# A change to a kernel

A Trainium2 kernel in raw Bass. Each change is traced through the code before it is run; then its result is given, and at the end why.

## The inputs

From the reference program:

~~~python
kernel_name = 'mk_xattn_seq_d1_seqx_r2_13e2b8'
_drawn_inputs = setup_inputs
def setup_inputs(seed: int=0):
    np.random.seed(seed)
    _w = jnp.asarray
    def _rec_inputs():
        import jax
        import jax.numpy as jnp
        _rk = jax.random.key(seed)
        x = -0.0002928 + 1 * jax.random.normal(jax.random.fold_in(_rk, 1), (8, 1024, 512), jnp.float32)
        _lenS = 1024 - jax.random.randint(jax.random.fold_in(_rk, 7), (8,), 0, max(1, 1024 // 4) + 1, jnp.int32)
        _lenS2 = 64 - jax.random.randint(jax.random.fold_in(_rk, 8), (8,), 0, max(1, 64 // 4) + 1, jnp.int32)
        _ctx_1024P = jax.random.normal(jax.random.fold_in(_rk, 11), (8, 16, 512), jnp.float32)
        _ctx_1024c = jax.random.dirichlet(jax.random.fold_in(_rk, 511), 0.3 * jnp.ones((16,), jnp.float32), (8, 64))
        _ctx_1024t = jnp.einsum('bsk,bkd->bsd', _ctx_1024c, _ctx_1024P)
        _ctx_1024t = _ctx_1024t * jax.lax.rsqrt(jnp.mean(jnp.square(_ctx_1024t)) + 1e-12) * 0.953939
        ctx_1024 = -1.39393e-06 + 0.999914 * (_ctx_1024t + 0.3 * jax.random.normal(jax.random.fold_in(_rk, 611), (8, 64, 512), jnp.float32))
        return (x, ctx_1024)
    x, ctx_1024 = _rec_inputs()
    def _L0_xattn_setup():
        import jax, jax.numpy as jnp
        import numpy as np
        D_MODEL = 512
        NUM_HEADS = 16
        D_K = D_MODEL // NUM_HEADS
        LN_EPS = 1e-05
        key = jax.random.key(seed)
        ks = jax.random.split(key, 9)
        B, S = (2, 1024)
        scale = 1.0 / np.sqrt(D_MODEL)
        return {'query': jax.random.normal(ks[0], (B, S, D_MODEL), jnp.float32), 'key': jax.random.normal(ks[1], (B, S, D_MODEL), jnp.float32), 'value': jax.random.normal(ks[2], (B, S, D_MODEL), jnp.float32), 'w_q': jax.random.normal(ks[3], (D_MODEL, D_MODEL), jnp.float32) * scale, 'w_k': jax.random.normal(ks[4], (D_MODEL, D_MODEL), jnp.float32) * scale, 'w_v': jax.random.normal(ks[5], (D_MODEL, D_MODEL), jnp.float32) * scale, 'w_o': jax.random.normal(ks[6], (D_MODEL, D_MODEL), jnp.float32) * scale, 'b_o': jnp.zeros((D_MODEL,), jnp.float32), 'ln_gamma': jnp.ones((D_MODEL,), jnp.float32), 'ln_beta': jnp.zeros((D_MODEL,), jnp.float32)}
    _L0_xattn_all = _L0_xattn_setup()
    _L0_xattn_in = {k: v for k, v in _L0_xattn_all.items() if k in ('w_q', 'w_k', 'w_v', 'w_o', 'b_o', 'ln_gamma', 'ln_beta')}
    del _L0_xattn_all
    return {'x': x, 'ctx_1024': ctx_1024, 'L0_xattn_w_q': _L0_xattn_in['w_q'], 'L0_xattn_w_k': _L0_xattn_in['w_k'], 'L0_xattn_w_v': _L0_xattn_in['w_v'], 'L0_xattn_w_o': _L0_xattn_in['w_o'], 'L0_xattn_b_o': _L0_xattn_in['b_o'], 'L0_xattn_ln_gamma': _L0_xattn_in['ln_gamma'], 'L0_xattn_ln_beta': _L0_xattn_in['ln_beta']}
def setup_inputs(seed=0):
    import zlib
    import numpy as np
    out = dict(_drawn_inputs(seed))
    spreads = {'L0_xattn_b_o': (0.0, 0.1),
     'L0_xattn_ln_gamma': (1.0, 0.2),
     'L0_xattn_ln_beta': (0.0, 0.1)}
    factors = {}
    for name, (base, spread) in spreads.items():
        noise = np.random.default_rng([zlib.crc32(name.encode()), seed]).standard_normal(out[name].shape)
        drawn = base * np.exp(spread * noise) if base else spread * noise
        out[name] = jnp.asarray(drawn.astype(out[name].dtype))
    for name, factor in factors.items():
        out[name] = (out[name] * factor).astype(out[name].dtype)
    return out
~~~

## The kernel

This version passes the check below.

~~~python
from contextlib import ExitStack
import concourse.bass as bass
from concourse import mybir
def cross_attention_kernel(nc, xT, x, ctxT, wqT, wkT, wvT, woT, b_o, gamma, beta, out):
    fp32, fp32r = mybir.dt.float32, mybir.dt.float32r
    ALU, ACT, AX = mybir.AluOpType, mybir.ActivationFunctionType, mybir.AxisListType
    P = 128
    DM, ROWS = xT.shape
    CTX_ROWS = ctxT.shape[1]
    BATCHES, HEADS = 8, 16
    KEYS = CTX_ROWS // BATCHES
    DK = DM // HEADS
    KT = DM // P
    CHUNK = 512
    CHUNKS = ROWS // CHUNK
    G = KT
    SLOTS = CHUNKS * G
    TILES = ROWS // P
    PER_BATCH = SLOTS // BATCHES
    OUT_LAG = 7
    SPLIT_AHEAD = 5
    BY_VECTOR = (57, 58, 62, 63)
    WARM = 10
    SCALE = float(DK) ** -0.5
    EPS = 1e-5
    assert CHUNKS == 2 * BATCHES and 2 * KEYS == P and KT * P == DM and TILES == SLOTS and DK == 32
    def wait(eng, sem, value):
        if value > 0:
            eng.wait_ge(sem, value)
    xT_v = xT.rearrange("(k p) n -> k p n", p=P)
    ctxT_v, wqT_v, wkT_v, wvT_v, woT_v = (
        a.rearrange("(k p) n -> k p n", p=P) for a in (ctxT, wqT, wkT, wvT, woT))
    with ExitStack() as ctx:
        def sb(name, shape, dt, stack=ctx):
            return stack.enter_context(nc.sbuf_tensor(name, shape, dt))
        def sem(name):
            return ctx.enter_context(nc.semaphore(name))
        def tiled(names, dt, stack=ctx):
            return [sb(name, [P, KT, DM], dt, stack) for name in names]
        with ExitStack() as raw:
            wq_raw, wo_raw, wv_raw = tiled(("wq_raw", "wo_raw", "wv_raw"), fp32, raw)
        wq_lo, wo_lo = tiled(("wq_lo", "wo_lo"), fp32r)
        with ExitStack() as first:
            wv_lo, wv_hi = tiled(("wv_lo", "wv_hi"), fp32r, first)
        z, y = (sb(n, [P, 4, DM], fp32) for n in ("z", "y"))
        wq_hi, wo_hi = tiled(("wq_hi", "wo_hi"), fp32r)
        keys_hi, keys_lo = (sb(n, [P, BATCHES, G, KEYS], fp32r) for n in ("keys_hi", "keys_lo"))
        values = sb("values", [P, BATCHES, G, 2, DK], fp32)
        ones = sb("ones", [P, DK], fp32)
        kbd_hi, kbd_lo = sb("kbd_hi", [P, 2, G, P], fp32r), sb("kbd_lo", [P, 2, G, P], fp32r)
        gamma_row, beta_row, bias_row = (sb(n, [P, DM], fp32) for n in ("gamma_row", "beta_row", "bias_row"))
        signs = sb("signs", [P, 2, KEYS], fp32)
        select = sb("select", [P, P], fp32r)
        xT_raw = sb("xT_raw", [P, KT, CHUNK], fp32)
        x_hi, x_lo = sb("x_hi", [P, 2, KT, CHUNK], fp32r), sb("x_lo", [P, 2, KT, CHUNK], fp32r)
        q_hi, q_lo = sb("q_hi", [P, 2, CHUNK], fp32r), sb("q_lo", [P, 2, CHUNK], fp32r)
        turned = sb("turned", [P, 2 * CHUNK], fp32)
        max_rows = sb("max_rows", [P, 2, CHUNK], fp32r)
        probs = sb("probs", [P, 2, 2, CHUNK], fp32)
        inverse, c_raw = sb("inverse", [P, CHUNK], fp32), sb("c_raw", [P, CHUNK], fp32)
        x_raw = sb("x_raw", [P, 8, DM], fp32)
        with ExitStack() as raw:
            wk_raw, _, ctx_raw = tiled(("wk_raw", "wk_hi_place", "ctx_raw"), fp32, raw)
        with ExitStack() as first:
            wk_lo, wk_hi, ctx_lo, ctx_hi = tiled(("wk_lo", "wk_hi", "ctx_lo", "ctx_hi"), fp32r, first)
        c_hi, c_lo = [None, None], [None, None]
        for odd in range(2):
            c_hi[odd] = sb(f"c_hi{odd}", [P, G, CHUNK], fp32r)
            c_lo[odd] = sb(f"c_lo{odd}", [P, G, CHUNK], fp32r)
        half_max = sb("half_max", [P, 2, 32], fp32)
        max_hl, max_turned = sb("max_hl", [P, 3, 32], fp32r), sb("max_turned", [P, 2, 32], fp32)
        stats = sb("stats", [P, 8, 6], fp32)
        mean_var = sb("mean_var", [P, 8, 2], fp32)
        log_var, rstd, shift = (sb(n, [P, 8], fp32) for n in ("log_var", "rstd", "shift"))
        eps_column = sb("eps_column", [P, 1], fp32)
        def ps(name, banks):
            return ctx.enter_context(nc.psum_tensor(name, [P, banks, 512], fp32))
        ps_s, ps_c, ps_q, ps_o = ps("ps_s", 4), ps("ps_c", 2), ps("ps_q", 1), ps("ps_o", 1)
        def out_bank(i):
            if i >= TILES - 2:
                return ps_s[:, i % 2, :]
            return (ps_q if i >= TILES - OUT_LAG and i % 2 else ps_o)[:, 0, :]
        def by_scalar(i):
            return i - sum(d < i for d in BY_VECTOR)
        ctx_loaded, wk_loaded, wv_loaded, wq_loaded = (
            [sem(f"{n}_loaded{k}") for k in range(KT)] for n in ("ctx", "wk", "wv", "wq"))
        wo_loaded, bias_loaded, gains_loaded = sem("wo_loaded"), sem("bias_loaded"), sem("gains_loaded")
        xT_loaded = [sem(f"xT_loaded{k}") for k in range(KT)]
        x_loaded = [sem(f"x_loaded{s}") for s in range(8)]
        x_biased = sem("x_biased")
        y_stored = [sem(f"y_stored{s}") for s in range(4)]
        keys_zeroed, consts_done, ones_done = sem("keys_zeroed"), sem("consts_done"), sem("ones_done")
        select_filled = sem("select_filled")
        first_keys_hi_done, first_keys_lo_done = sem("first_keys_hi_done"), sem("first_keys_lo_done")
        keys_product, keys_hi_done, keys_lo_done = sem("keys_product"), sem("keys_hi_done"), sem("keys_lo_done")
        values_product, even_values_done, odd_values_done = (
            sem("values_product"), sem("even_values_done"), sem("odd_values_done"))
        kbd_filled = [sem(f"kbd_filled{s}") for s in range(2)]
        ctx_hi_done, wk_hi_done, wq_hi_done, wv_hi_done, wo_hi_done = (
            sem(f"{n}_hi_done") for n in ("ctx", "wk", "wq", "wv", "wo"))
        ctx_lo_done, wk_lo_done, wq_lo_done, wv_lo_done, wo_lo_done = (
            sem(f"{n}_lo_done") for n in ("ctx", "wk", "wq", "wv", "wo"))
        x_hi_done, x_lo_done = sem("x_hi_done"), sem("x_lo_done")
        q_product, q_hi_done, q_lo_done = sem("q_product"), sem("q_hi_done"), sem("q_lo_done")
        scores_done, turned_done, half_max_done = sem("scores_done"), sem("turned_done"), sem("half_max_done")
        upper_max_done, row_max_done, max_hi_done = sem("upper_max_done"), sem("row_max_done"), sem("max_hi_done")
        max_lo_done, max_turned_done = sem("max_lo_done"), sem("max_turned_done")
        max_rows_filled = [sem(f"max_rows_filled{s}") for s in range(2)]
        first_halves_done = sem("first_halves_done")
        shifted_done, exp_done = sem("shifted_done"), sem("exp_done")
        c_product, log_sum_done, inverse_done, c_raw_done = (
            sem(n) for n in ("c_product", "log_sum_done", "inverse_done", "c_raw_done"))
        c_hi_done, c_lo_done = sem("c_hi_done"), sem("c_lo_done")
        o_product, z_done, stats_done, mean_var_done = (
            sem(n) for n in ("o_product", "z_done", "stats_done", "mean_var_done"))
        log_var_done, rstd_done, shift_done, normed_done, scaled_done, y_done = (
            sem(n) for n in ("log_var_done", "rstd_done", "shift_done", "normed_done", "scaled_done", "y_done"))
        last_scaled_done, last_y_done = sem("last_scaled_done"), sem("last_y_done")
        mean_negated_done = sem("mean_negated_done")
        def key_blocks(t, s, j):
            return t[DK * j:DK * (j + 1), s, :, KEYS * (j % 2):KEYS * (j % 2 + 1)]
        def fill_keys(queue, b, part, j):
            t, bd = ((keys_hi, kbd_hi), (keys_lo, kbd_lo))[part]
            queue.dma_start(key_blocks(bd, b % 2, j).bitcast(fp32), t[DK * j:DK * (j + 1), b, :, :].bitcast(fp32)
                            ).then_inc(kbd_filled[b % 2], 16)
        def projected_values(parity, head):
            return ps_o[KEYS * parity:KEYS * (parity + 1), 0, :].rearrange(
                "k (g p h d) -> k g p h d", g=G, p=2, h=2)[:, :, :, head, :]
        block = ctx.enter_context(nc.Block())
        @block.sync
        def _(sp):
            def load(raw, k, src, loaded):
                sp.dma_start(raw[:, k, :], src[k, :, :]).then_inc(loaded[k], 16)
            def load_xT(u):
                sp.dma_start(xT_raw[:, u % KT, :], xT_v[u % KT, :, CHUNK * (u // KT):CHUNK * (u // KT + 1)]
                             ).then_inc(xT_loaded[u % KT], 16)
            for k in range(KT):
                load(ctx_raw, k, ctxT_v, ctx_loaded)
                load(wk_raw, k, wkT_v, wk_loaded)
            for k in range(KT):
                load(wq_raw, k, wqT_v, wq_loaded)
            for u in range(KT):
                load_xT(u)
            for k in range(KT):
                load(wv_raw, k, wvT_v, wv_loaded)
            sp.wait_ge(consts_done, 1)
            for pair in range(2):
                for part in range(2):
                    for head in range(2):
                        row = 64 * pair + 8 * part + 4 * head + pair
                        sp.dma_start(select[row:row + 1, KEYS * head:KEYS * (head + 1)].bitcast(fp32),
                                     signs[0:1, part, :]).then_inc(select_filled, 16)
            for u in range(KT, SPLIT_AHEAD + 3):
                sp.wait_ge(x_lo_done, u - KT + 1)
                load_xT(u)
            def load_x(i):
                wait(sp, z_done, i - 7)
                sp.dma_start(x_raw[:, i % 8, :], x[P * i:P * (i + 1), :]).then_inc(x_loaded[i % 8], 16)
            def fill_max_rows(n):
                sp.wait_ge(max_turned_done, n + 1)
                wait(sp, shifted_done, n - 1)
                for pair in range(2):
                    for part in range(2):
                        row = 64 * pair + 8 * part
                        sp.dma_start(max_rows[row:row + 8, n % 2, :].bitcast(fp32).rearrange("p (b j) -> p b j", j=32),
                                     max_turned[:, part, :]).then_inc(max_rows_filled[n % 2], 16)
            def load_ahead(t):
                u = t + SPLIT_AHEAD + 3
                if u < SLOTS:
                    sp.wait_ge(x_lo_done, u - KT + 1)
                    load_xT(u)
            def next_keys(t):
                b, r = t // PER_BATCH + 1, t % PER_BATCH
                if b < BATCHES and r < 4:
                    if r == 0:
                        wait(sp, scores_done, t)
                    for f in (2 * r, 2 * r + 1):
                        fill_keys(sp, b, f // 4, f % 4)
            def store(i):
                if i in BY_VECTOR:
                    sp.wait_ge(last_y_done, BY_VECTOR.index(i) + 1)
                else:
                    sp.wait_ge(y_done, by_scalar(i) + 1)
                sp.dma_start(out[P * i:P * (i + 1), :], y[:, i % 4, :]).then_inc(y_stored[i % 4], 16)
            for quadrant, head in enumerate((0, 2, 1, 3)):
                sp.dma_start(wo_raw[DK * quadrant:DK * (quadrant + 1), :, :],
                             woT.rearrange("(k h d) n -> h d k n", k=KT, h=4)[head, :, :, :]).then_inc(wo_loaded, 16)
            sp.dma_start(bias_row[:, :], b_o.partition_broadcast(P)).then_inc(bias_loaded, 16)
            for row, src in ((gamma_row, gamma), (beta_row, beta)):
                sp.dma_start(row[:, :], src.partition_broadcast(P)).then_inc(gains_loaded, 16)
            for i in range(4):
                load_x(i)
            sp.wait_ge(keys_zeroed, 2)
            sp.wait_ge(keys_lo_done, G)
            for t in range(OUT_LAG):
                fill_max_rows(t)
                load_ahead(t)
                if 2 <= t <= 5:
                    load_x(t + 2)
                next_keys(t)
            load_ahead(OUT_LAG)
            for t in range(OUT_LAG + 1, SLOTS):
                load_x(t)
                load_ahead(t)
                if t >= OUT_LAG + 2:
                    store(t - OUT_LAG - 2)
                fill_max_rows(t - 1)
                next_keys(t)
            fill_max_rows(SLOTS - 1)
            for i in (55, 57, 56, 58, 59, 60, 62, 61, 63):
                store(i)
            for s in range(4):
                sp.wait_ge(y_stored[s], 16 * TILES // 4)
        @block.tensor
        def _(pe):
            def three_passes(dst, pairs, first=True, last=True):
                passes = [p for (l_hi, l_lo), (r_hi, r_lo) in pairs
                          for p in ((l_lo, r_hi), (l_hi, r_lo), (l_hi, r_hi))]
                for n, (lhs, rhs) in enumerate(passes):
                    mm = nc.tensor.matmul(dst, lhs, rhs, start=(first and n == 0),
                                          stop=(last and n == len(passes) - 1))
                return mm
            pe.wait_ge(keys_zeroed, 1)
            for _ in range(WARM):
                nc.tensor.matmul(ps_c[:, 0, :], kbd_hi[:, 0, 0, :], kbd_hi[:, 0, :, :], start=True, stop=True)
            for k in range(KT):
                pe.wait_ge(ctx_lo_done, k + 1)
                pe.wait_ge(wk_lo_done, k + 1)
                for g in range(G):
                    dims = slice(g * P, (g + 1) * P)
                    mm = three_passes(ps_s[:, g, :], [((wk_hi[:, k, dims], wk_lo[:, k, dims]),
                                                       (ctx_hi[:, k, :], ctx_lo[:, k, :]))],
                                      first=(k == 0), last=(k == KT - 1))
                    if k == KT - 1:
                        mm.then_inc(keys_product, 1)
            def project_queries(n):
                c, g = divmod(n, G)
                wait(pe, q_lo_done, n)
                if g == 0 and c > 0:
                    pe.wait_ge(x_lo_done, KT * (c + 1))
                for k in range(KT):
                    if n == 0:
                        pe.wait_ge(x_lo_done, k + 1)
                        pe.wait_ge(wq_lo_done, k + 1)
                    mm = three_passes(ps_q[:, 0, :], [
                        ((wq_hi[:, k, g * P:(g + 1) * P], wq_lo[:, k, g * P:(g + 1) * P]),
                         (x_hi[:, c % 2, k, :], x_lo[:, c % 2, k, :]))], first=(k == 0), last=(k == KT - 1))
                mm.then_inc(q_product, 1)
            def project_values(b2, ks):
                if ks[0] == 0:
                    wait(pe, even_values_done, 2 * b2)
                    wait(pe, odd_values_done, 2 * b2)
                keys = slice(b2 * P, (b2 + 1) * P)
                for k in ks:
                    if b2 == 0:
                        pe.wait_ge(wv_lo_done, k + 1)
                    mm = three_passes(ps_o[:, 0, :], [((ctx_hi[:, k, keys], ctx_lo[:, k, keys]),
                                                       (wv_hi[:, k, :], wv_lo[:, k, :]))],
                                      first=(k == 0), last=(k == KT - 1))
                if ks[-1] == KT - 1:
                    mm.then_inc(values_product, 1)
            def score(n):
                b, g, s = n // PER_BATCH, n % G, n % 2
                wait(pe, q_lo_done, n + 1)
                if n == 0:
                    pe.wait_ge(first_keys_hi_done, 4)
                    pe.wait_ge(first_keys_lo_done, 4)
                elif n % PER_BATCH == 0:
                    pe.wait_ge(kbd_filled[b % 2], 16 * 8 * ((b + 1) // 2))
                wait(pe, exp_done, n - 1)
                for step, (lhs, rhs) in enumerate(((kbd_lo, q_hi), (kbd_hi, q_lo), (kbd_hi, q_hi))):
                    for pair in range(2):
                        rows = slice(64 * pair, 64 * (pair + 1))
                        mm = nc.tensor.matmul(ps_s[:, 2 * s + pair, :], lhs[rows, b % 2, g, :], rhs[rows, s, :],
                                              start=(step == 0), stop=(step == 2))
                mm.then_inc(scores_done, 1)
            def subtract_max(n):
                if n == 0:
                    pe.wait_ge(select_filled, 16 * 8)
                pe.wait_ge(max_rows_filled[n % 2], 64 * (n // 2 + 1))
                for pair in range(2):
                    rows = slice(64 * pair, 64 * (pair + 1))
                    mm = nc.tensor.matmul(ps_s[:, 2 * (n % 2) + pair, :], select[rows, :], max_rows[rows, n % 2, :],
                                          start=False, stop=True, skip_group_check=True)
                mm.then_inc(shifted_done, 1)
            def combine_values(n):
                b, g = n // PER_BATCH, n % G
                pe.wait_ge(exp_done, n + 1)
                wait(pe, c_raw_done, n)
                if n == 0:
                    pe.wait_ge(ones_done, 1)
                if n % PER_BATCH == 0:
                    pe.wait_ge(odd_values_done if b % 2 else even_values_done, 2 * (b // 2 + 1))
                for what in range(2):
                    for pair in range(2):
                        for head in range(2):
                            rows, col = slice(64 * head, 64 * (head + 1)), 64 * (what ^ head) + 32 * pair
                            mm = nc.tensor.matmul(ps_c[col:col + DK, head, :],
                                                  ones[rows, :] if what else values[rows, b, g, pair, :],
                                                  probs[rows, n % 2, pair, :], start=True, stop=True)
                mm.then_inc(c_product, 1)
            def project_output(i, ks=range(KT)):
                c, t = divmod(i, G)
                rows = slice(t * P, (t + 1) * P)
                if ks[0] == 0:
                    if i == TILES - OUT_LAG:
                        pe.wait_ge(q_lo_done, SLOTS)
                    elif i >= TILES - 2:
                        pe.wait_ge(exp_done, SLOTS - 1)
                    elif i < TILES - OUT_LAG:
                        pe.wait_ge(z_done, i)
                    else:
                        pe.wait_ge(z_done, i - 1)
                for k in ks:
                    pe.wait_ge(c_lo_done, G * c + k + 1)
                    mm = three_passes(out_bank(i), [((c_hi[c % 2][:, k, rows], c_lo[c % 2][:, k, rows]),
                                                     (wo_hi[:, k, :], wo_lo[:, k, :]))],
                                      first=(k == 0), last=(k == KT - 1))
                if k == KT - 1:
                    mm.then_inc(o_product, 1)
            def project_both(n, i, second):
                qc, g = divmod(n, G)
                oc, t = divmod(i, G)
                lower, upper = slice(0, 64), slice(64, 128)
                dims, tile = slice(g * P, (g + 1) * P), slice(t * P, (t + 1) * P)
                w, x_ = (wq_hi, wq_lo), (x_hi, x_lo)
                cx, wo = (c_hi[oc % 2], c_lo[oc % 2]), (wo_hi, wo_lo)
                def query(half, k, step):
                    l, r = ((1, 0), (0, 1), (0, 0))[step]
                    return nc.tensor.matmul(ps_q[:, 0, :], w[l][half, k, dims], x_[r][half, qc % 2, k, :],
                                            start=(half is lower and k == 0 and step == 0),
                                            stop=(half is upper and k == KT - 1 and step == 2))
                def output(half, k, step):
                    l, r = ((1, 0), (0, 1), (0, 0))[step]
                    return nc.tensor.matmul(ps_o[:, 0, :], cx[l][half, k, tile], wo[r][half, k, :],
                                            start=(half is upper and k == 0 and step == 0),
                                            stop=(half is lower and k == KT - 1 and step == 2))
                if not second:
                    if i == 0:
                        pe.wait_ge(wo_lo_done, KT)
                        pe.wait_ge(even_values_done, 2 * KT)
                        pe.wait_ge(odd_values_done, 2 * KT)
                    wait(pe, z_done, i)
                    wait(pe, q_lo_done, n)
                    for k in range(KT):
                        if t == 0:
                            pe.wait_ge(c_lo_done, G * oc + k + 1)
                        if g == 0:
                            pe.wait_ge(x_lo_done, KT * qc + k + 1)
                        for step in range(3):
                            query(lower, k, step)
                            mm = output(upper, k, step)
                    mm.then_inc(first_halves_done, 1)
                else:
                    pe.wait_ge(first_halves_done, i + 1)
                    for k in range(KT):
                        for step in range(3):
                            mm_q, mm_o = query(upper, k, step), output(lower, k, step)
                            if k == KT - 1 and step == 2:
                                mm_q.then_inc(q_product, 1)
                                mm_o.then_inc(o_product, 1)
            first_half, second_half = range(KT // 2), range(KT // 2, KT)
            project_queries(0)
            project_values(0, first_half)
            for t in range(OUT_LAG):
                score(t)
                project_queries(t + 1)
                if 1 <= t <= 3:
                    subtract_max(t - 1)
                if t == 0:
                    project_values(0, second_half)
                else:
                    project_values((t + 1) // 2, first_half if t % 2 else second_half)
                if 3 < t < OUT_LAG - 1:
                    subtract_max(t - 1)
                if t >= 2:
                    combine_values(t - 2)
            for t in range(OUT_LAG, SLOTS - 1):
                project_both(t + 1, t - OUT_LAG, False)
                subtract_max(t - 2)
                project_both(t + 1, t - OUT_LAG, True)
                score(t)
                combine_values(t - 2)
            subtract_max(61)
            project_output(56, first_half)
            score(63)
            project_output(56, second_half)
            project_output(57, range(KT))
            combine_values(61)
            project_output(58, first_half)
            subtract_max(62)
            project_output(58, second_half)
            combine_values(62)
            project_output(59, first_half)
            subtract_max(63)
            project_output(59, second_half)
            combine_values(63)
            project_output(60, range(KT - 1))
            project_output(61, range(KT - 1))
            project_output(62, first_half)
            project_output(60, (KT - 1,))
            project_output(61, (KT - 1,))
            project_output(62, second_half)
            project_output(63, range(KT))
        @block.scalar
        def _(act):
            nc.scalar.preload_act_table_set("natural_log_exp_and_others")
            def to_hi(dst, src):
                return nc.scalar.activation(dst, src, ACT.Copy)
            def split_hi(hi, raw, k, loaded, done):
                act.wait_ge(loaded[k], 16)
                to_hi(hi[:, k, :], raw[:, k, :]).then_inc(done, 1)
            def split_x(u):
                c, k = divmod(u, KT)
                act.wait_ge(xT_loaded[k], 16 * (c + 1))
                if k == 0:
                    wait(act, q_product, KT * (c - 1))
                to_hi(x_hi[:, c % 2, k, :], xT_raw[:, k, :]).then_inc(x_hi_done, 1)
            def even_values(b2):
                act.wait_ge(values_product, b2 + 1)
                for head in range(2):
                    to_hi(values[64 * head:64 * (head + 1), 2 * b2, :, :, :], projected_values(0, head)
                          ).then_inc(even_values_done, 1)
            def queries_to_hi(n):
                wait(act, scores_done, n - 1)
                act.wait_ge(q_product, n + 1)
                to_hi(q_hi[:, n % 2, :], ps_q[:, 0, :]).then_inc(q_hi_done, 1)
            def negate_max(n):
                act.wait_ge(row_max_done, n + 1)
                wait(act, max_turned_done, n)
                nc.scalar.activation(max_hl[:, 1, :], max_hl[:, 0, :].bitcast(fp32), ACT.Identity, scale=-1.0
                                     ).then_inc(max_hi_done, 1)
            def log_sums(n):
                act.wait_ge(c_product, n + 1)
                wait(act, c_raw_done, n)
                nc.scalar.activation(inverse[0:64, :], ps_c[64:128, 0, :], ACT.Ln)
                nc.scalar.activation(inverse[64:128, :], ps_c[0:64, 1, :], ACT.Ln).then_inc(log_sum_done, 1)
            def invert_sums(n):
                act.wait_ge(log_sum_done, n + 1)
                nc.scalar.activation(inverse[:, :], inverse[:, :], ACT.Exp, scale=-1.0).then_inc(inverse_done, 1)
            def context_to_hi(n):
                c, g = divmod(n, G)
                if n == 0:
                    act.wait_ge(keys_product, G)
                if n == G:
                    act.wait_ge(values_product, KT)
                if g == 0:
                    wait(act, o_product, G * (c - 1))
                act.wait_ge(c_raw_done, n + 1)
                to_hi(c_hi[c % 2][:, g, :], c_raw[:, :]).then_inc(c_hi_done, 1)
            def invert_deviation(i):
                s = i % 8
                act.wait_ge(mean_var_done, i + 1)
                wait(act, normed_done, i - 7)
                nc.scalar.activation(log_var[:, s:s + 1], mean_var[:, s, 1:2], ACT.Ln, bias=eps_column[:, :]
                                     ).then_inc(log_var_done, 1)
                act.wait_ge(log_var_done, i + 1)
                nc.scalar.activation(rstd[:, s:s + 1], log_var[:, s:s + 1], ACT.Exp, scale=-0.5
                                     ).then_inc(rstd_done, 1)
            def normalise(i):
                s, c = i % 4, i % 8
                act.wait_ge(shift_done, by_scalar(i) + 1)
                wait(act, y_stored[s], 16 * (i // 4))
                nc.scalar.activation(y[:, s, :], z[:, s, :], ACT.Identity, bias=shift[:, c:c + 1],
                                     scale=rstd[:, c:c + 1]).then_inc(normed_done, 1)
            def shift_mean(i):
                c = i % 8
                nc.scalar.activation(shift[:, c:c + 1], mean_var[:, c, 0:1], ACT.Identity, scale=-1.0
                                     ).then_inc(mean_negated_done, 1)
                act.wait_ge(mean_negated_done, by_scalar(i) - by_scalar(59) + 1)
                act.wait_ge(rstd_done, i + 1)
                nc.scalar.activation(shift[:, c:c + 1], shift[:, c:c + 1], ACT.Identity, scale=rstd[:, c:c + 1]
                                     ).then_inc(shift_done, 1)
            def exponentiate(n):
                act.wait_ge(shifted_done, n + 1)
                wait(act, c_product, n - 1)
                nc.scalar.activation(probs[:, n % 2, :, :], ps_s[:, 2 * (n % 2):2 * (n % 2) + 2, :], ACT.Exp,
                                     scale=SCALE).then_inc(exp_done, 1)
            for k in range(KT):
                split_hi(ctx_hi, ctx_raw, k, ctx_loaded, ctx_hi_done)
                split_hi(wk_hi, wk_raw, k, wk_loaded, wk_hi_done)
            for k in range(KT):
                split_hi(wq_hi, wq_raw, k, wq_loaded, wq_hi_done)
            for u in range(KT):
                split_x(u)
            for g in range(G):
                act.wait_ge(keys_product, g + 1)
                to_hi(keys_hi[:, :, g, :], ps_s[:, g, :].rearrange("p (b k) -> p b k", k=KEYS)).then_inc(keys_hi_done, 1)
            act.wait_ge(keys_zeroed, 2)
            act.wait_ge(keys_hi_done, G)
            for j in range(4):
                to_hi(key_blocks(kbd_hi, 0, j), keys_hi[DK * j:DK * (j + 1), 0, :, :].bitcast(fp32)
                      ).then_inc(first_keys_hi_done, 1)
            queries_to_hi(0)
            for u in range(KT, SPLIT_AHEAD):
                split_x(u)
            for t in range(OUT_LAG):
                if t >= 3:
                    log_sums(t - 3)
                    invert_sums(t - 3)
                split_x(t + SPLIT_AHEAD)
                if 3 <= t < 3 + KT:
                    if t == 3:
                        act.wait_ge(wo_loaded, 16 * 4)
                    to_hi(wo_hi[:, t - 3, :], wo_raw[:, t - 3, :]).then_inc(wo_hi_done, 1)
                queries_to_hi(t + 1)
                negate_max(t)
                if 1 <= t < OUT_LAG - 1:
                    exponentiate(t - 1)
                if t % 2 == 0:
                    even_values(t // 2)
                if t >= 3:
                    context_to_hi(t - 3)
            for t in range(OUT_LAG, SLOTS - 1):
                i = t - OUT_LAG - 1
                if i >= 1:
                    normalise(i - 1)
                log_sums(t - 3)
                invert_sums(t - 3)
                if t + SPLIT_AHEAD < SLOTS:
                    split_x(t + SPLIT_AHEAD)
                if i >= 0:
                    negate_max(t - 1)
                exponentiate(t - 2)
                context_to_hi(t - 3)
                if i >= 0:
                    invert_deviation(i)
                queries_to_hi(t + 1)
            normalise(54)
            exponentiate(61)
            log_sums(60)
            invert_sums(60)
            negate_max(62)
            invert_deviation(55)
            normalise(55)
            context_to_hi(60)
            log_sums(61)
            negate_max(63)
            invert_sums(61)
            exponentiate(62)
            context_to_hi(61)
            log_sums(62)
            invert_sums(62)
            exponentiate(63)
            invert_deviation(56)
            invert_deviation(57)
            context_to_hi(62)
            normalise(56)
            log_sums(63)
            invert_sums(63)
            invert_deviation(58)
            context_to_hi(63)
            for i in (59, 60, 61):
                invert_deviation(i)
                shift_mean(i)
                normalise(i)
            invert_deviation(62)
            invert_deviation(63)
        @block.vector
        def _(dve):
            def to_lo(dst, whole, hi):
                return nc.vector.tensor_tensor(dst, whole, hi.bitcast(fp32), ALU.subtract)
            def split_lo(raw, hi, lo, k, hi_done, lo_done):
                dve.wait_ge(hi_done, k + 1)
                to_lo(lo[:, k, :], raw[:, k, :], hi[:, k, :]).then_inc(lo_done, 1)
            def odd_values(b2):
                dve.wait_ge(values_product, b2 + 1)
                for head in range(2):
                    nc.vector.tensor_copy(values[64 * head:64 * (head + 1), 2 * b2 + 1, :, :, :],
                                          projected_values(1, head)).then_inc(odd_values_done, 1)
            def queries_to_lo(n):
                dve.wait_ge(q_hi_done, n + 1)
                to_lo(q_lo[:, n % 2, :], ps_q[:, 0, :], q_hi[:, n % 2, :]).then_inc(q_lo_done, 1)
            for t in (kbd_hi, kbd_lo):
                nc.vector.memset(t[:, :, :, :].bitcast(fp32), 0.0).then_inc(keys_zeroed, 1)
            for k in range(KT):
                split_lo(ctx_raw, ctx_hi, ctx_lo, k, ctx_hi_done, ctx_lo_done)
                split_lo(wk_raw, wk_hi, wk_lo, k, wk_hi_done, wk_lo_done)
            for k in range(KT):
                split_lo(wq_raw, wq_hi, wq_lo, k, wq_hi_done, wq_lo_done)
            for k in range(KT):
                dve.wait_ge(x_hi_done, k + 1)
                to_lo(x_lo[:, 0, k, :], xT_raw[:, k, :], x_hi[:, 0, k, :]).then_inc(x_lo_done, 1)
            for g in range(G):
                dve.wait_ge(keys_hi_done, g + 1)
                to_lo(keys_lo[:, :, g, :], ps_s[:, g, :].rearrange("p (b k) -> p b k", k=KEYS), keys_hi[:, :, g, :]
                      ).then_inc(keys_lo_done, 1)
            for j in range(4):
                dims = slice(DK * j, DK * (j + 1))
                to_lo(key_blocks(kbd_lo, 0, j), ps_s[dims, :, 0:KEYS], keys_hi[dims, 0, :, :]
                      ).then_inc(first_keys_lo_done, 1)
            queries_to_lo(0)
            def turn_scores(n):
                s = n % 2
                dve.wait_ge(scores_done, n + 1)
                nc.vector.transpose(turned[:, :], ps_s[:, 2 * s:2 * s + 2, :].rearrange("p b r -> p (b r)")
                                    ).then_inc(turned_done, 1)
            def half_maxima(n):
                dve.wait_ge(turned_done, n + 1)
                nc.vector.tensor_reduce(half_max[:, 0, :], turned[:, :].rearrange("p (b i) -> p b i", i=32),
                                        axis=AX.X, op=ALU.max).then_inc(half_max_done, 1)
            def fold_halves(n):
                dve.wait_ge(half_max_done, n + 1)
                if n == 0:
                    dve.wait_ge(consts_done, 1)
                for first in (0, 64):
                    nc.vector.tensor_reduce(half_max[first:first + 32, 1, :],
                                            half_max[first + 32:first + 64, 0, :].unsqueeze(2),
                                            axis=AX.X, op=ALU.max).then_inc(upper_max_done, 1)
                dve.wait_ge(upper_max_done, 2 * (n + 1))
                wait(dve, max_hi_done, n)
                nc.vector.tensor_reduce(max_hl[:, 0, :].bitcast(fp32), half_max[:, :, :].rearrange("p h b -> p b h"),
                                        axis=AX.X, op=ALU.max).then_inc(row_max_done, 1)
            def turn_max(n):
                dve.wait_ge(max_hi_done, n + 1)
                nc.vector.tensor_reduce(max_hl[:, 2, :].bitcast(fp32),
                                        max_hl[:, 0:2, :].bitcast(fp32).rearrange("p h b -> p b h"),
                                        axis=AX.X, op=ALU.add).then_inc(max_lo_done, 1)
                dve.wait_ge(max_lo_done, n + 1)
                if n >= 1:
                    dve.wait_ge(max_rows_filled[(n - 1) % 2], 64 * ((n - 1) // 2 + 1))
                nc.vector.transpose(max_turned[:, :, :].rearrange("p h b -> p (h b)"),
                                    max_hl[:, 1:3, :].bitcast(fp32).rearrange("p h b -> p (h b)")
                                    ).then_inc(max_turned_done, 1)
            def divide(n):
                dve.wait_ge(inverse_done, n + 1)
                wait(dve, c_lo_done, n)
                nc.vector.tensor_tensor(c_raw[0:64, :], ps_c[0:64, 0, :], inverse[0:64, :], ALU.mult)
                nc.vector.tensor_tensor(c_raw[64:128, :], ps_c[64:128, 1, :], inverse[64:128, :], ALU.mult
                                        ).then_inc(c_raw_done, 1)
            def add_residual(i):
                dve.wait_ge(o_product, i + 1)
                dve.wait_ge(x_biased, i + 1)
                if i - 4 in BY_VECTOR:
                    dve.wait_ge(last_scaled_done, BY_VECTOR.index(i - 4) + 1)
                elif i >= 4:
                    dve.wait_ge(normed_done, by_scalar(i - 4) + 1)
                nc.vector.tensor_tensor(z[:, i % 4, :], out_bank(i), x_raw[:, i % 8, :], ALU.add).then_inc(z_done, 1)
            def statistics(i):
                dve.wait_ge(z_done, i + 1)
                nc.vector.bn_stats(stats[:, i % 8, :], z[:, i % 4, :]).then_inc(stats_done, 1)
                dve.wait_ge(stats_done, i + 1)
                wait(dve, shift_done, i - 7)
                nc.vector.bn_aggr(mean_var[:, i % 8, :], stats[:, i % 8, :]).then_inc(mean_var_done, 1)
            def finish(i):
                s, c, nth = i % 4, i % 8, BY_VECTOR.index(i) + 1
                dve.wait_ge(mean_var_done, i + 1)
                wait(dve, y_stored[s], 16 * (i // 4))
                nc.vector.scalar_tensor_tensor(out=y[:, s, :], in0=z[:, s, :], scalar=mean_var[:, c, 0:1],
                                               in1=gamma_row[:, :], op0=ALU.subtract, op1=ALU.mult
                                               ).then_inc(last_scaled_done, 1)
                dve.wait_ge(rstd_done, i + 1)
                dve.wait_ge(last_scaled_done, nth)
                nc.vector.scalar_tensor_tensor(out=y[:, s, :], in0=y[:, s, :], scalar=rstd[:, c:c + 1],
                                               in1=beta_row[:, :], op0=ALU.mult, op1=ALU.add).then_inc(last_y_done, 1)
            for t in range(OUT_LAG):
                turn_scores(t)
                half_maxima(t)
                fold_halves(t)
                if t >= 3:
                    divide(t - 3)
                queries_to_lo(t + 1)
                if t == OUT_LAG - 1:
                    odd_values(t // 2)
                turn_max(t)
                if t % 2 == 0 and t < OUT_LAG - 1:
                    odd_values(t // 2)
            for t in range(OUT_LAG, SLOTS - 2):
                i = t - OUT_LAG
                if i >= 1:
                    turn_scores(t - 1)
                    half_maxima(t - 1)
                if i >= 1:
                    fold_halves(t - 1)
                divide(t - 3)
                if i >= 1:
                    statistics(i - 1)
                    turn_max(t - 1)
                add_residual(i)
                queries_to_lo(t + 1)
            turn_scores(61)
            half_maxima(61)
            fold_halves(61)
            turn_max(61)
            divide(59)
            statistics(54)
            add_residual(55)
            queries_to_lo(63)
            statistics(55)
            turn_scores(62)
            half_maxima(62)
            fold_halves(62)
            turn_scores(63)
            turn_max(62)
            divide(60)
            half_maxima(63)
            fold_halves(63)
            add_residual(56)
            turn_max(63)
            divide(61)
            add_residual(57)
            statistics(56)
            add_residual(58)
            statistics(57)
            divide(62)
            statistics(58)
            add_residual(59)
            finish(57)
            divide(63)
            finish(58)
            statistics(59)
            add_residual(60)
            statistics(60)
            add_residual(61)
            statistics(61)
            add_residual(62)
            statistics(62)
            finish(62)
            add_residual(63)
            statistics(63)
            finish(63)
        @block.gpsimd
        def _(pool):
            nc.gpsimd.memset(eps_column[:, :], EPS)
            nc.gpsimd.memset(signs[:, 0, :], 1.0)
            nc.gpsimd.memset(signs[:, 1, :], -1.0)
            nc.gpsimd.memset(half_max[:, 1, :], 0.0)
            nc.gpsimd.memset(max_rows[:, :].bitcast(fp32), 0.0)
            nc.gpsimd.memset(select[:, :].bitcast(fp32), 0.0).then_inc(consts_done, 1)
            nc.gpsimd.memset(ones[:, :], 1.0).then_inc(ones_done, 1)
            for k in range(KT):
                pool.wait_ge(wv_loaded[k], 16)
                nc.gpsimd.tensor_copy(wv_hi[:, k, :], wv_raw[:, k, :]).then_inc(wv_hi_done, 1)
                pool.wait_ge(wv_hi_done, k + 1)
                nc.gpsimd.tensor_tensor(wv_lo[:, k, :], wv_raw[:, k, :], wv_hi[:, k, :].bitcast(fp32), ALU.subtract
                                        ).then_inc(wv_lo_done, 1)
            def split_x(u):
                c, k = divmod(u, KT)
                pool.wait_ge(x_hi_done, u + 1)
                if u == KT:
                    pool.wait_ge(x_lo_done, KT)
                nc.gpsimd.tensor_tensor(x_lo[:, c % 2, k, :], xT_raw[:, k, :],
                                        x_hi[:, c % 2, k, :].bitcast(fp32), ALU.subtract).then_inc(x_lo_done, 1)
            def context_to_lo(n):
                c, g = divmod(n, G)
                pool.wait_ge(c_hi_done, n + 1)
                nc.gpsimd.tensor_tensor(c_lo[c % 2][:, g, :], c_raw[:, :], c_hi[c % 2][:, g, :].bitcast(fp32),
                                        ALU.subtract).then_inc(c_lo_done, 1)
            def add_bias(i):
                if i == 0:
                    pool.wait_ge(bias_loaded, 16)
                pool.wait_ge(x_loaded[i % 8], 16 * (i // 8 + 1))
                nc.gpsimd.tensor_tensor(x_raw[:, i % 8, :], x_raw[:, i % 8, :], bias_row[:, :], ALU.add
                                        ).then_inc(x_biased, 1)
            def shift_mean(i):
                s = i % 8
                pool.wait_ge(rstd_done, i + 1)
                wait(pool, normed_done, i - 7)
                nc.gpsimd.tensor_scalar(shift[:, s:s + 1], mean_var[:, s, 0:1], rstd[:, s:s + 1], -1.0,
                                        ALU.mult, ALU.mult).then_inc(shift_done, 1)
            def scale(i):
                s = i % 4
                if i == 0:
                    pool.wait_ge(gains_loaded, 32)
                pool.wait_ge(normed_done, by_scalar(i) + 1)
                nc.gpsimd.tensor_tensor(y[:, s, :], y[:, s, :], gamma_row[:, :], ALU.mult).then_inc(scaled_done, 1)
                pool.wait_ge(scaled_done, by_scalar(i) + 1)
                nc.gpsimd.tensor_tensor(y[:, s, :], y[:, s, :], beta_row[:, :], ALU.add).then_inc(y_done, 1)
            for u in range(KT, SPLIT_AHEAD):
                split_x(u)
            for t in range(OUT_LAG):
                split_x(t + SPLIT_AHEAD)
                if 3 <= t < 3 + KT:
                    k = t - 3
                    pool.wait_ge(wo_hi_done, k + 1)
                    nc.gpsimd.tensor_tensor(wo_lo[:, k, :], wo_raw[:, k, :],
                                            wo_hi[:, k, :].bitcast(fp32), ALU.subtract).then_inc(wo_lo_done, 1)
                if t >= 3:
                    context_to_lo(t - 3)
                if t >= 4:
                    add_bias(2 * t - 8)
                    add_bias(2 * t - 7)
            for t in range(OUT_LAG, SLOTS - 1):
                i = t - OUT_LAG - 1
                if i >= 1:
                    scale(i - 1)
                if t + SPLIT_AHEAD < SLOTS:
                    split_x(t + SPLIT_AHEAD)
                add_bias(t - 1)
                context_to_lo(t - 3)
                if i >= 0:
                    shift_mean(i)
            scale(54)
            add_bias(62)
            add_bias(63)
            shift_mean(55)
            scale(55)
            context_to_lo(60)
            context_to_lo(61)
            shift_mean(56)
            context_to_lo(62)
            scale(56)
            context_to_lo(63)
            for i in (59, 60, 61):
                scale(i)
def kernel(x, ctx_1024, L0_xattn_w_q, L0_xattn_w_k, L0_xattn_w_v, L0_xattn_w_o, L0_xattn_b_o,
           L0_xattn_ln_gamma, L0_xattn_ln_beta):
    import numpy as np
    import concourse.bacc as bacc
    from concourse.bass_utils import run_bass_kernel_spmd
    x = np.asarray(x)
    rows = x.reshape(-1, x.shape[-1])
    ctx_rows = np.asarray(ctx_1024).reshape(-1, x.shape[-1])
    arrays = {"xT": rows.T, "x": rows, "ctxT": ctx_rows.T,
              "wqT": np.asarray(L0_xattn_w_q).T, "wkT": np.asarray(L0_xattn_w_k).T,
              "wvT": np.asarray(L0_xattn_w_v).T, "woT": np.asarray(L0_xattn_w_o).T,
              "b_o": np.asarray(L0_xattn_b_o), "gamma": np.asarray(L0_xattn_ln_gamma),
              "beta": np.asarray(L0_xattn_ln_beta)}
    arrays = {f"in_{name}": np.ascontiguousarray(a) for name, a in arrays.items()}
    nc = bacc.Bacc("TRN2", target_bir_lowering=False, num_devices=1)
    args = [nc.dram_tensor(name, a.shape, mybir.dt.from_np(a.dtype), kind="ExternalInput").ap()
            for name, a in arrays.items()]
    out = nc.dram_tensor("out", rows.shape, mybir.dt.from_np(rows.dtype), kind="ExternalOutput").ap()
    cross_attention_kernel(nc, *args, out)
    result = run_bass_kernel_spmd(nc, [arrays], core_ids=[0])
    return result.results[0]["out"].reshape(x.shape)
~~~

## The check

Each version is built for the chip and then run in the instruction-level simulator with its race detector on. The run must end, and the outputs must be finite and agree with the reference within bounds. A version can fail by a data race, a semaphore race, a deadlock, NaN or inf, wrong values, a read of memory that it has not written, or a refusal by the build. The simulator fills memory that was never written with NaN and refuses most reads of bytes that still belong to an earlier tile. The race detector takes semaphore waits and drains, with what follows from them, as order. Queue order serves between TensorE's matmuls and transposes, except in the row-tile case below; on another engine it does not order a compute instruction's write after an earlier compute instruction's read, whatever the distance. It also counts as data races, when nothing orders them, two engines on one PSUM bank and 32-partition quadrant, reads included; two matmuls from different row tiles of one tiling mode into one bank and quadrant; and two Pool instructions in which different Q7 cores both read or both write the same 16 partitions, the cores being counted from each operand's start partition. A wait on an engine's compute instruction covers its earlier compute instructions. Most reads of SBUF or PSUM bytes last written under another tensor's name are refused, padding included.

## Change 1, to the kernel above

~~~diff
--- before.py
+++ after.py
@@ -106,7 +106,6 @@
         upper_max_done, row_max_done, max_hi_done = sem("upper_max_done"), sem("row_max_done"), sem("max_hi_done")
         max_lo_done, max_turned_done = sem("max_lo_done"), sem("max_turned_done")
         max_rows_filled = [sem(f"max_rows_filled{s}") for s in range(2)]
-        first_halves_done = sem("first_halves_done")
         shifted_done, exp_done = sem("shifted_done"), sem("exp_done")
         c_product, log_sum_done, inverse_done, c_raw_done = (
             sem(n) for n in ("c_product", "log_sum_done", "inverse_done", "c_raw_done"))
@@ -349,10 +348,8 @@
                             pe.wait_ge(x_lo_done, KT * qc + k + 1)
                         for step in range(3):
                             query(lower, k, step)
-                            mm = output(upper, k, step)
-                    mm.then_inc(first_halves_done, 1)
+                            output(upper, k, step)
                 else:
-                    pe.wait_ge(first_halves_done, i + 1)
                     for k in range(KT):
                         for step in range(3):
                             mm_q, mm_o = query(upper, k, step), output(lower, k, step)
~~~

### Trace

1. The diff, hunk by hunk.
 - Hunk 1 removes the semaphore `first_halves_done`.
 - Hunk 2a drops `mm.then_inc(first_halves_done, 1)` after the `second=False` branch of `project_both`. It also drops the `mm =` binding there.
 - Hunk 2b drops `pe.wait_ge(first_halves_done, i + 1)` at the head of the `second=True` branch.
 - Banks concerned: `ps_q` (1 bank) and `ps_o` (1 bank), both written by TensorE only inside `project_both`. No shape, index or buffer changes.

2. Hunk 1: is the name still used? The increment and the wait were its only uses, and both go. No `NameError` arises. In the second branch `mm_q` and `mm_o` are bound locally, and nothing reads `mm`. Closed by `mm_q.then_inc(q_product, 1)`.

3. Hunk 2b, deadlock: removing a wait cannot block PE, and nobody else waited on this semaphore. `q_product` still receives one increment per n: `project_queries(0..7)` gives 8, and `project_both` with n = 8..63 gives 56, total 64. `o_product` receives i = 0..55 from `project_both` and 56..63 from `project_output`. The counts hold.

4. First trip, t = 7: `project_both(8, 0, False)`. With `lower = slice(0, 64)` and `upper = slice(64, 128)`, it issues 4 × 3 pairs.
 - `query(lower, k, step)`: contraction over partitions 0-63, row tile 0, into `ps_q[:, 0, :]`, all four quadrants.
 - `output(upper, k, step)`: contraction over partitions 64-127, row tile 64, into `ps_o[:, 0, :]`.
 Within this half each bank has one row tile only, so the concurrent pair is in different banks. That part is clean.

5. Then `subtract_max(5)`. It does `pe.wait_ge(max_rows_filled[1], 64 * 3)`, then one matmul from rows 0-63 into `ps_s` bank 2 and one from rows 64-127 into bank 3. These touch neither `ps_q` nor `ps_o`.

6. Then `project_both(8, 0, True)`. It now opens directly with `query(upper, 0, 0)` into `ps_q[:, 0, :]` from row tile 64, and `output(lower, 0, 0)` into `ps_o[:, 0, :]` from row tile 0. So `ps_q` goes from row tile 0 to row tile 64, and `ps_o` from row tile 64 to row tile 0, in the same bank and all the same quadrants. Both halves use 64-row by 128-column tiles, one tiling mode.

7. Does queue order suffice? The Trainium skill's PSUM page says different row tiles must not access the same bank at once, that software must synchronise them, and that two such writes into one bank × quadrant raise the collision error or give silently wrong sums. The check likewise excludes row tiles from TensorE queue order. Queue order therefore does not close this.

8. Does some other wait cover the first half? The only wait between the halves is the one in `subtract_max(5)`. It is met by the DMAs of `fill_max_rows(5)` (and 1 and 3 before it), which wait for `max_turned_done` ≥ 6 and `shifted_done` ≥ 4. `turn_max(5)` on Vector follows from `max_hi_done`, `row_max_done` and in the end `scores_done` ≥ 6, from `score(5)`, which was issued before the first half of t = 7. `shifted_done` ≥ 4 comes from `subtract_max(3)`, also earlier. No increment in that chain comes from `project_both(8, 0, False)`. The first half itself now carries no increment at all, so nothing can know of its completion before the second half.

9. A middle trip, t = 30: `project_both(31, 23, False)`, then `subtract_max(28)` waiting on `max_rows_filled[0]` ≥ 64 * 15, fed from `score(28)` and `shifted_done` ≥ 27. These are again older than the first half. Last trip, t = 62: `project_both(63, 55, False)`, `subtract_max(60)`, same shape. All 56 trips lack the order.

10. Are trips ordered between themselves? `query(lower)` of the next trip waits `q_lo_done` ≥ n, which follows `q_product` on the previous `mm_q`. `output(upper)` waits `z_done` ≥ i, which follows `o_product`. Both close, so the fault is confined to the boundary between halves.

11. Are the values at risk? `start` stays on the first-issued matmul of each bank (`half is lower and k == 0 and step == 0` for queries, `upper` for outputs). If the simulator executes in issue order, the sums are unchanged, so wrong values are not the primary finding.

12. Weighing: the removed increment and wait were the only order between writes from two row tiles into `ps_q`, and likewise `ps_o`. The missing order holds on every schedule and appears first at t = 7, before any output depends on it. The other counts and names close. The forecast is a data race reported between the first-half and second-half matmuls on one PSUM bank.

Verdict before the run: it fails with a data race (chance of passing: 4 in 100).

### Result

The version failed with a data race.

~~~text
PsumBankConflict: PSUM bank conflict (core 0): PE WRITE(ps_q) and the earlier PE WRITE(ps_q) both use PSUM bank 6, partitions 0-31, and nothing orders them: the earlier instruction is PE instruction #317 and engine PE is only synchronized with PE instructions through #286. PSUM collision: two Tensor Engine matmuls from different row tiles (stationary operands at SBUF partitions 0 and 64, tiling mode 64x128) write the same PSUM bank quadrant (partitions 0-127 and 0-127) without ordering. The PE array runs different row tiles of one tiling mode concurrently; on trn2 this is NRT error 1004 (PSUM_COLLISION) at 4 or more fp32 columns per matmul and silently wrong sums at 1-2 columns.
Prior Instruction I-1302 :  PE Matmult out=[dt.float32@ps_q_set:[[512, 128], [1, 512]]] in=[dt.float32r@x_hi_set+1536:[[4096, 64], [1, 512]], dt.float32r@wq_hi_set+1536:[[2048, 64], [1, 128]]] start_tensor_calc=False stop_tensor_calc=False tile_size=(64, 128) tile_position=(0, 0) 
Current Instruction I-1307 :  PE Matmult out=[dt.float32@ps_q_set:[[512, 128], [1, 512]]] in=[dt.float32r@x_hi_set+262144:[[4096, 64], [1, 512]], dt.float32r@wq_lo_set+131072:[[2048, 64], [1, 128]]] start_tensor_calc=False stop_tensor_calc=False tile_size=(64, 128) tile_position=(64, 0) 
~~~

## Trying a fix

Steps 6 to 8 found this fault: with `first_halves_done` gone, nothing orders #317's `ps_q` write from row tile 64 after I-1302's from row tile 0, PE being synchronized only through #286. The second half needs a PE completion later than the first half; `subtract_max`'s `shifted_done` increment supplies it.

~~~diff
--- before.py
+++ after.py
@@ -351,4 +351,5 @@
                             output(upper, k, step)
                 else:
+                    pe.wait_ge(shifted_done, n - 2)
                     for k in range(KT):
                         for step in range(3):
~~~

At trip t, n is t + 1, and `subtract_max(t - 2)` lifts `shifted_done` to t - 1, which is n - 2: 6 at the first trip, 61 at the last. Its last matmul follows the whole first half, so its completion covers both banks. Later increments are issued after the wait, so neither a deadlock nor a semaphore race should arise. The remaining risk is how the detector credits earlier matmuls of the other row tile, as it did before. Chance of passing: 95 in 100.

The patched version passed the check.

The pass confirms that waiting on `shifted_done` orders the two halves; it was not run on a chip. The fault is cured with more order than needed: the second half also waits for `subtract_max`, giving up their overlap. The separate semaphore and increment stay removed, but a wait returns. The cause's "#317's `ps_q` write from row tile 64" is false: the message gives #317 to the earlier write, from row tile 0.

## Why change 1 failed

The deciding rule is on the Trainium skill's PSUM page and in the check: two matmuls from different row tiles of one tiling mode may not write one bank and quadrant unordered, and program order does not serve there. Before the change, `mm.then_inc(first_halves_done, 1)` and `pe.wait_ge(first_halves_done, i + 1)` protected these writes. Whether a chip would be harmed too was not run: the rule gives error 1004 at 4 or more fp32 columns, and these matmuls write 512, but `subtract_max`'s two matmuls stand between the halves.

The trace in hindsight. The forecast was right. Step 8 decided it, after steps 6 and 7 had set out the row-tile swap and the rule. The recounted values agree with the code: 8 + 56 query products, `64 * 3`, `64 * 15`, `shifted_done` ≥ 27, 56 trips.

One statement in step 1 is false: `ps_q` and `ps_o` are not written by TensorE only inside `project_both`, since `project_queries`, `project_values` and `project_output` write them too. That does not touch the finding. Step 8's "nothing can know of its completion before the second half" goes too far: no wait there used it, but the `shifted_done` increment of `subtract_max(5)`, issued after the first half, does cover it. The patched version waits on that increment.

The failing run settles that no other wait ordered the halves on `ps_q` at the first trip. The same swap on `ps_o`, named in step 6, was not reported, since the run stopped at `ps_q`; the patched version orders it through the same wait. Step 11, on the values with the halves unordered, remains not run.

To carry over. When a wait of TensorE is removed, check whether matmuls on its two sides write one PSUM bank and quadrant from different row tiles of one tiling mode, and whether any remaining wait covers the earlier ones. An increment already carried by a later TensorE instruction can supply that cover.
